# A change to a kernel

A Trainium2 kernel in raw Bass. Each change is traced through the code before it is run; then its result is given, and at the end why.

## The inputs

From the reference program:

~~~python
kernel_name = 'mk_decoder_preln_d1_seqx_r8_259a26'
~~~

The reference program's inputs, by name, type and shape:

~~~text
x: float32 [32, 64, 256]
ctx_2048: float32 [32, 64, 256]
L0_attn_Wq: float32 [256, 256]
L0_attn_Wk: float32 [256, 256]
L0_attn_Wv: float32 [256, 256]
L0_attn_Wo: float32 [256, 256]
L0_xattn_Wq: float32 [256, 256]
L0_xattn_bq: float32 [256]
L0_xattn_Wkv: float32 [256, 512]
L0_xattn_bkv: float32 [512]
L0_xattn_Wp: float32 [256, 256]
L0_xattn_bp: float32 [256]
L0_ffn_gate: float32 [8, 256]
L0_ffn_expert_bias: float32 [8]
L0_ffn_w1: float32 [8, 128, 256]
L0_ffn_w2: float32 [8, 256, 128]
L0_ffn_w3: float32 [8, 128, 256]
L0_ffn_shared_w1: float32 [128, 256]
L0_ffn_shared_w2: float32 [256, 128]
L0_ffn_shared_w3: float32 [128, 256]
~~~

## The kernel

This version passes the check below. Parts that the changes do not touch are left out, as marked.

~~~python
from contextlib import ExitStack
import numpy as np
import concourse.bass as bass
from concourse import mybir
F32 = mybir.dt.float32
BF16 = mybir.dt.bfloat16
F16 = mybir.dt.float16
U16 = mybir.dt.uint16
I32 = mybir.dt.int32
ALU = mybir.AluOpType
ACT = mybir.ActivationFunctionType
AX = mybir.AxisListType
P = 128
D = 256
C = D // P
H = 16
HD = D // H
G = 4
E = 8
EG = 4
F = 128
NTOK = 32 * 64
T = NTOK // P
SEQ = 64
# ... lines 25 to 31 stand in the diff
FOLDED = (1, 2, 5, 6, 9, 10, 13, 14)
LN255 = float(np.log(255.0))
MAGIC = 1.5 * 2.0 ** 23
FLOOR = 1e-8
MARK = 3e38
UNIT = 2.0 ** -24
class Tile:
    def __init__(self, idx):
        self.idx, self.par = idx, idx % 2
    def __add__(self, n):
        return Tile(self.idx + n)
    def starts(self):
        return self.idx == 0
    def exists(self):
        return 0 <= self.idx < T
    def count(self, n, extra=0):
        return self.idx * n + extra
    def due(self, n, extra=0):
        return self.idx * n + extra if self.idx * n + extra > 0 else None
    def pairs(self, n, extra=0):
        return self.idx // 2 * n + extra
def over_tiles(body):
    for t in range(T + 2):
        body(Tile(t))
def layer_kernel(nc, a):
    with ExitStack() as ctx:
        def sb(name, shape, dt=F32):
            return ctx.enter_context(nc.sbuf_tensor(name, shape, dt))
        def sem(name):
            return ctx.enter_context(nc.semaphore(name))
        ident = sb("ident", [P, P])
        ident_bf = sb("ident_bf", [P, P], BF16)
        ident_f16 = sb("ident_f16", [P, P], F16)
# ... lines 65 to 72 left out
        w_xq = sb("w_xq", [P, C, D])
        b_xq = sb("b_xq", [1, D])
        early = sb("early", [P, 4 * D])
        w_kv = early[:].rearrange("p (c n) -> p c n", c=C)
        b_k = sb("b_k", [1, D])
        b_v = sb("b_v", [P, C])
        w_p = sb("w_p", [P, C, D])
        b_p = sb("b_p", [1, D])
        w_gate = sb("w_gate", [P, C, E])
        b_expert = sb("b_expert", [P, E])
        w_s1 = sb("w_s1", [P, C, F])
        w_s3 = sb("w_s3", [P, C, F])
        w_s2 = sb("w_s2", [F, D])
        w_1 = sb("w_1", [P, E, C, F], BF16)
        w_3 = sb("w_3", [P, E, C, F], BF16)
        w_2 = sb("w_2", [F, E, D], BF16)
        v_max = sb("v_max", [P, C])
        v_scale = sb("v_scale", [P, C])
        v_inv = sb("v_inv", [P, C])
        k_scale = sb("k_scale", [P, 2 * H])
        k_inv = sb("k_inv", [P, 2 * H])
        keys = sb("keys", [P, H // 2, NTOK], BF16)
        values = sb("values", [P, T, H // 2, 3, HD], F16)
        def beside_zeros(buf, i, h):
            j = h // G % 2
            return buf[:, i, G * (h // (2 * G)) + h % G, j:j + 2, :].rearrange("p a d -> p (a d)")
        score = sb("score", [P, RING, NTOK])
# ... lines 100 to 113 stand in the diff
        x_two = sb("x_two", [P, D])
        x_out = sb("x_out", [P, D])
        stats = sb("stats", [P, 3, 6])
        mean_var = sb("mean_var", [P, 3, 2])
        var_eps = sb("var_eps", [P, 3])
        rstd = sb("rstd", [P, 3])
        shift = sb("shift", [P, 3])
        normed = sb("normed", [P, 3, D])
        normed_t = sb("normed_t", [P, 3, C, P])
        qk = sb("qk", [P, 2 * H, HD])
        qk_sin = sb("qk_sin", [P, 2 * H, HD])
        qk_rot = sb("qk_rot", [P, 2 * H, HD])
        v_tok = sb("v_tok", [P, HD, H])
        product = sb("product", [P, 2, G, H, HD])
        folded = sb("folded", [P, 2, G, H, HD // 2])
        hs = sb("hs", [P, H, H])
        hs_max = sb("hs_max", [P, H])
        hs_exp = sb("hs_exp", [P, H, H])
        hs_sum = sb("hs_sum", [P, H])
        hs_inv = sb("hs_inv", [P, H])
        ho = sb("ho", [P, H, HD])
        ho_n = sb("ho_n", [P, H, HD])
        ho_t = sb("ho_t", [P, C, P])
        q_inv = sb("q_inv", [P, H])
        q_parts = sb("q_parts", [P, H, 4, HD], BF16)
        sum_inv = sb("sum_inv", [P, H])
        sum_wide = sb("sum_wide", [P, D])
# ... lines 141 to 159 left out
        def key_bank(u):
            return ps_score[:, u % 3 // 2, u % 3 % 2, :]
# ... lines 162 to 165 left out
        def slot(h, i):
            return (h + i) % 2
        ps_score = ctx.enter_context(nc.psum_tensor("ps_score", [P, 2, 2, KEYS], F32))
        ps_pv = ctx.enter_context(nc.psum_tensor("ps_pv", [P, 512], F32))
        bank = {n: ctx.enter_context(nc.psum_tensor(f"ps_{n}", [P, 512], F32)) for n in (5, 6, 7)}
# ... lines 171 to 173 left out
        bank_bf = {n: bank[n][:, :].bitcast(BF16) for n in bank}
# ... lines 175 to 199 left out
        bias_ready = sem("bias_ready")
        prob_ready = sem("prob_ready")
        turn_made = sem("turn_made")
        turn_kept = sem("turn_kept")
        pv_done = sem("pv_done")
        x_loaded = [sem(f"x_loaded{i}") for i in range(2)]
        ln_stat = [sem(f"ln_stat{i}") for i in range(3)]
        ln_scaled = [sem(f"ln_scaled{i}") for i in range(3)]
        ln_done = [sem(f"ln_done{i}") for i in range(3)]
        ln_turned = [sem(f"ln_turned{i}") for i in range(3)]
        ln_kept = [sem(f"ln_kept{i}") for i in range(3)]
        qkv_made = sem("qkv_made")
        qkv_kept = sem("qkv_kept")
        rope_done = sem("rope_done")
        multiplied = sem("multiplied")
        fold_done = sem("fold_done")
        reduced = sem("reduced")
        hs_shift = sem("hs_shift")
        hs_exped = sem("hs_exped")
        hs_summed = sem("hs_summed")
        ho_done = sem("ho_done")
        ho_turned = sem("ho_turned")
        ho_kept = sem("ho_kept")
        ho_projected = sem("ho_projected")
        one_done = sem("one_done")
        xq_made = sem("xq_made")
# ... lines 226 to 231 stand in the diff
        xo_kept = sem("xo_kept")
        xo_done = sem("xo_done")
        xo_projected = sem("xo_projected")
        two_done = sem("two_done")
        gate_made = sem("gate_made")
        shared_made = sem("shared_made")
        gate_exped = sem("gate_exped")
        gate_chain = sem("gate_chain")
        last_chain = sem("last_chain")
        gate_spread = sem("gate_spread")
        gate_kept = sem("gate_kept")
        routed_kept = sem("routed_kept")
        shared_tanhed = sem("shared_tanhed")
        shared_chain = sem("shared_chain")
        hidden_made = sem("hidden_made")
        hidden_tanhed = sem("hidden_tanhed")
        hidden_chain = sem("hidden_chain")
        moe_made = sem("moe_made")
        out_done = sem("out_done")
        stored = sem("stored")
        settled = sem("settled")
        def over(ap, n):
            return ap.unsqueeze(2).to_broadcast([P, ap.shape[1], n])
        block = ctx.enter_context(nc.Block())
        @block.sync
        def _(sp):
            def load_x(t):
# ... lines 259 to 261 left out
                sp.dma_start(x_in[:, t.par, :], a["x"][bass.ds(t.idx, 1)].rearrange("o p d -> (o p) d")
                             ).then_inc(x_loaded[t.par], 16)
# ... lines 264 to 268 left out
            for q in range(T // 4):
                sp.dma_start(cond_t[:, :, KEYS * q:KEYS * q + KEYS], a["cond_t"][q]).then_inc(cond_loaded[q], 16)
# ... lines 271 to 295 left out
        def _(pool):
# ... lines 297 to 299 left out
            pool.memset(values[:, :, :, 1, :].rearrange("p a g d -> p (a g) d"), 0.0).then_inc(zeros_set, 1)
# ... lines 301 to 484 left out
                    score_products(3, a)
                if m.exists() and t.exists():
                    choose(m)
                if a.exists():
                    fold(2, a)
                    fold(3, a)
                    fold_more(2, a)
                    fold_more(3, a)
                if m.exists() and t.exists():
                    route(0, m)
                    route(1, m)
                if a.exists():
                    shift_scores(a)
                    value_products(0, a)
                    value_products(1, a)
                    fold(G, a)
                    fold(G + 1, a)
                    fold_more(G, a)
                    fold_more(G + 1, a)
            def all_scores(t):
                for j in range(0, G, 2):
                    score_products(j, t)
                    score_products(j + 1, t)
                    for i in (j, j + 1):
                        fold(i, t)
                    for i in (j, j + 1):
# ... lines 511 to 516 stand in the diff
            ln_scale(0, second)
            shift_scores(first)
            value_products(0, first)
            value_products(1, first)
            fold(G, first)
            fold(G + 1, first)
            fold_more(G, first)
            fold_more(G + 1, first)
            value_products(2, first)
            value_products(3, first)
            fold(G + 2, first)
            fold(G + 3, first)
            fold_more(G + 2, first)
            fold_more(G + 3, first)
            norm_ho(first)
            rope(second)
            ln_scale(1, first)
            all_scores(second)
            shift_scores(second)
            ln_scale(0, Tile(2))
            value_products(0, second)
            value_products(1, second)
            fold(G, second)
            fold(G + 1, second)
            fold_more(G, second)
            fold_more(G + 1, second)
            over_tiles(body)
        @block.scalar
        def _(act):
            act.wait_ge(qkv_loaded, 16 * 4)
            act.copy(ident_bf[:], ident[:]).then_inc(ident_cast, 1)
            act.copy(ident_f16[:], ident[:]).then_inc(ident_cast, 1)
            def keep_keys(t):
                act.wait_ge(k_turned, t + 1)
                act.copy(keys[:, :, P * t:P * t + P], ps_pv[:, :].bitcast(BF16).rearrange("p (a q) -> p a q", a=H // 2)
                         ).then_inc(keys_ready, 1)
            def high_part_of_keys(u):
# ... lines 554 to 559 left out
                act.copy(k_parts[:, r, :, :, 0, :].rearrange("p a h d -> p (a h) d"),
                         key_bank(u).rearrange("p (h d) -> p h d", d=HD)).then_inc(k_high, 1)
            def middle_part_of_keys(u):
                r = u % 2
                act.wait_ge(k_rested, u + 1)
                act.copy(k_parts[:, r, :, :, 1, :].rearrange("p a h d -> p (a h) d"),
                         key_bank(u).rearrange("p (h d) -> p h d", d=HD)).then_inc(k_mid, 1)
            def bias_values(u):
                act.wait_ge(vt_product, u + 1)
                c, q = u // 4, u % 4
                act.activation(v_t[:, c, KEYS * q:KEYS * q + KEYS], ps_score[:, 1, 1, :], ACT.Identity,
# ... lines 571 to 582 left out
            def keep_values(w):
                act.wait_ge(v_turned, w + 1)
                act.copy(values[:, 4 * w:4 * w + 4, :, 0::2, :].rearrange("p a g j d -> p (a g) j d"),
                         ps_score[:, w // 2, w % 2, :].bitcast(F16).rearrange("p (g j d) -> p g j d", j=2, d=HD)
# ... lines 587 to 595 left out
            def ln_keep(kind, t):
# ... lines 597 to 599 left out
                if kind == 2:
                    if (due := t.due(2)) is not None:
                        act.wait_ge(routed_kept, due)
                act.copy(normed_t[:, kind].rearrange("p c q -> p (c q)"), bank[5][:, 0:D]).then_inc(ln_kept[kind], 1)
            def keep_qkv(i, t):
                act.wait_ge(qkv_made, t.count(2, i + 1))
                if i == 0:
                    if (due := t.due(4)) is not None:
                        act.wait_ge(rope_done, due)
                    act.copy(qk[:].rearrange("p h d -> p (h d)"), bank[6][:, :]).then_inc(qkv_kept, 1)
                else:
                    if (due := t.due(8)) is not None:
                        act.wait_ge(multiplied, due)
                    act.copy(v_tok[:].rearrange("p d h -> p h d"), heads(own_bank(t)[:, 0:D])).then_inc(qkv_kept, 1)
            def head_exp(t):
                act.wait_ge(hs_shift, t.count(2, 2))
                if (due := t.due(2)) is not None:
                    act.wait_ge(hs_summed, due)
                if (due := t.due(8)) is not None:
                    act.wait_ge(multiplied, due)
                act.activation(hs_exp[:], hs[:], ACT.Exp, scale=HD ** -0.5).then_inc(hs_exped, 1)
            def keep_ho(t):
                act.wait_ge(ho_turned, t.count(1, 1))
                if (due := t.due(1)) is not None:
                    act.wait_ge(ho_projected, due)
                act.copy(ho_t[:].rearrange("p c q -> p (c q)"), bank[5][:, 0:D]).then_inc(ho_kept, 1)
            def keep_queries(t):
# ... lines 627 to 633 stand in the diff
                if (due := t.due(H, h - RING + 1)) is not None:
                    act.wait_ge(turn_made, due)
                if h == 2 and t.starts():
                    act.wait_ge(k_split, T // 2)
                if h == 0:
                    if (due := (t + -1).due(1)) is not None:
                        act.wait_ge(sum_inverted, due)
                act.activation(prob[:, s, :].bitcast(U16), score[:, s, :], ACT.Exp,
                               bias=exp_bias[:, s:s + 1], scale=-1.0,
                               accum_out=prob_sum[:, t.par, h:h + 1]).then_inc(prob_ready, 1)
            def keep_turned(h, t):
                act.wait_ge(turn_made, t.count(H, h + 1))
                if t.starts() and h == 0:
# ... lines 647 to 655 stand in the diff
                act.wait_ge(pv_done, t.count(H, H))
                if (due := t.due(1)) is not None:
                    act.wait_ge(xo_done, due)
                act.copy(xo_raw[:].rearrange("p c q -> p (c q)"), ps_pv[:, 0:D]).then_inc(xo_kept, 1)
            def keep_one(t):
                act.wait_ge(ln_stat[1], t.count(2, 1))
                if (due := (t + -1).due(1)) is not None:
                    act.wait_ge(xo_projected, due)
                act.copy(x_one[:, t.par, :], one_bank(t)[:, 0:D]).then_inc(one_done, 1)
            def keep_two(t):
                act.wait_ge(ln_stat[2], t.count(2, 1))
                if (due := t.due(1)) is not None:
                    act.wait_ge(out_done, due)
                act.copy(x_two[:], bank[6][:, 0:D]).then_inc(two_done, 1)
            def gate_exponentials(t):
                act.wait_ge(gate_made, t.count(1, 1))
                if (due := t.due(13, -11)) is not None:
                    act.wait_ge(gate_chain, due)
                act.activation(gate_exp[:], bank[5][:, 0:E], ACT.Exp, scale=-1.0).then_inc(gate_exped, 1)
            def shared_tanhs(t):
                act.wait_ge(shared_made, t.count(1, 1))
                if (due := t.due(2)) is not None:
                    act.wait_ge(shared_chain, due)
                act.activation(shared_tanh[:], bank[7][:, 0:P], ACT.Tanh, scale=0.5).then_inc(shared_tanhed, 1)
            def keep_gates(i, t):
                act.wait_ge(gate_spread, t.count(2, i + 1))
                if (due := t.due(2)) is not None:
                    act.wait_ge(routed_kept, due)
                act.copy(gate_wide[:, EG * i:EG * i + EG, :].rearrange("p e q -> p (e q)"), bank[6 + i][:, :]
                         ).then_inc(gate_kept, 1)
            def hidden_tanh(i, t):
                act.wait_ge(hidden_made, t.count(4, 2 * i + 1))
                if (due := t.due(4, 2 * i)) is not None:
                    act.wait_ge(hidden_chain, due)
                act.activation(tanh[:].rearrange("p e q -> p (e q)"), bank[(5, 7)[i]][:, :], ACT.Tanh, scale=0.5
                               ).then_inc(hidden_tanhed, 1)
            def body(t):
                a, n, m, o = t + 2, t + 1, t + -1, t + -2
                late = 2 if t.starts() else 0
                behind = late // 2
                for h in range(H):
                    if o.exists() and h == 1:
                        hidden_tanh(1, o)
                    if m.exists() and h == 15:
                        hidden_tanh(0, m)
                    if t.starts() and h == 2:
                        head_exp(n)
                    if a.exists():
                        if h == 1 + behind:
                            ln_apply(0, x_in[:, a.par, :], a)
                        if h == 2 + behind:
                            ln_keep(0, a)
                        if h == 4 + behind:
# ... lines 709 to 715 stand in the diff
                    if n.exists() and h == 7 + late:
                        keep_ho(n)
                    if n.exists() and h == 8 + late:
                        keep_one(n)
                    if m.exists():
                        if h == 8:
                            ln_apply(2, x_two[:], m)
                        if h == 9:
                            ln_keep(2, m)
                        if h == 10:
                            gate_exponentials(m)
                    if n.exists():
                        if h == 10 + late:
                            ln_apply(1, x_one[:, n.par, :], n)
                        if h == 11 + late:
                            ln_keep(1, n)
                    if m.exists() and h == 12:
                        shared_tanhs(m)
                    if n.exists() and h == 13 + late:
                        keep_queries(n)
                    if m.exists() and t.exists() and h in (13, 14):
                        keep_gates(h - 13, m)
                    if a.exists() and h == 14:
                        head_exp(a)
                    if h >= TURN and t.exists() and h not in DVE_KEEPS:
                        keep_turned(h - TURN, t)
                    if h < TURN and m.exists() and h not in DVE_KEEPS:
# ... lines 743 to 773 left out
        def _(dve):
# ... lines 775 to 876 left out
            def quantise_queries(t):
# ... lines 878 to 880 left out
                dve.tensor_scalar(q_neg[:, t.par, :], q_max, -HD ** -0.5 / 127.0, -FLOOR, ALU.mult, ALU.min
                                  ).then_inc(q_chain, 1)
                dve.wait_ge(q_chain, t.count(5, 2))
                dve.reciprocal(q_inv[:], q_neg[:, t.par, :]).then_inc(q_chain, 1)
                dve.wait_ge(q_chain, t.count(5, 3))
                dve.scalar_tensor_tensor(out=q_float, in0=heads(bank[6][:, 0:D]), scalar=-HD ** -0.5,
                                         in1=over(q_inv[:], HD), op0=ALU.mult, op1=ALU.mult).then_inc(q_chain, 1)
                dve.wait_ge(q_chain, t.count(5, 4))
                if (due := t.due(1)) is not None:
                    dve.wait_ge(q_turned, due)
                dve.tensor_scalar(q_parts[:, :, 0:3, :], q_float.unsqueeze(2).to_broadcast([P, H, 3, HD]),
                                  MAGIC, MAGIC, ALU.add, ALU.subtract).then_inc(q_chain, 1)
            def keep_scores(h, t):
                s = h % RING
                for i in range(2):
                    dve.wait_ge(score_made, t.count(2 * H, 2 * h + i + 1))
                    if i == 0:
                        if h == 0:
                            dve.wait_ge(vt_product, T // 2)
                            dve.wait_ge(k_product, T // 2)
                        if (due := t.due(H, h - RING + 1)) is not None:
                            dve.wait_ge(prob_ready, due)
                        if h == 0:
                            dve.wait_ge(q_chain, t.count(5, 5))
                    dve.tensor_scalar(score[:, s, HALF * i:HALF * i + HALF], ps_score[:, slot(h, i)].rearrange("p b k -> p (b k)"),
                                      q_neg[:, t.par, h:h + 1], None, ALU.mult, ALU.min,
                                      accum_out=low[:, s, i:i + 1]).then_inc(score_kept, 1)
            def bias(h, t):
                dve.wait_ge(score_kept, t.count(2 * H, 2 * h + 2))
                if (due := t.due(H, h - RING + 1)) is not None:
                    dve.wait_ge(prob_ready, due)
                s = h % RING
                dve.tensor_scalar(exp_bias[:, s:s + 1], low[:, s, 0:1], low[:, s, 1:2], LN255, ALU.min, ALU.add
# ... lines 914 to 922 stand in the diff
                dve.wait_ge(prob_ready, t.count(H, H))
                if (due := t.due(2)) is not None:
                    dve.wait_ge(sum_spread, due)
                dve.reciprocal(sum_inv[:], prob_sum[:, t.par, :]).then_inc(sum_inverted, 1)
            def cross_norm(t):
                dve.wait_ge(sum_turned, t.count(1, 1))
                dve.wait_ge(xo_kept, t.count(1, 1))
                if (due := t.due(1)) is not None:
                    dve.wait_ge(xo_projected, due)
                dve.tensor_tensor(xo_t[:].rearrange("p c q -> p (c q)"), bank[5][:, 0:D],
                                  xo_raw[:].rearrange("p c q -> p (c q)"), ALU.mult).then_inc(xo_done, 1)
            def choose_last(t):
                raised, sig, biased, marked, best = (last_gate[:, i, :] for i in range(5))
                dve.wait_ge(gate_exped, t.count(1, 1))
                dve.tensor_scalar(raised, gate_exp[:], 1.0, None, ALU.add).then_inc(last_chain, 1)
                dve.wait_ge(last_chain, 1)
                dve.reciprocal(sig, raised).then_inc(last_chain, 1)
                dve.wait_ge(last_chain, 2)
                dve.scalar_tensor_tensor(out=biased, in0=sig, scalar=1.0, in1=b_expert[:], op0=ALU.mult, op1=ALU.add
                                         ).then_inc(last_chain, 1)
                dve.wait_ge(last_chain, 3)
                dve.max(best, biased).then_inc(last_chain, 1)
                dve.wait_ge(last_chain, 4)
                dve.memset(best[:, 2:8], -MARK).then_inc(last_chain, 1)
                dve.wait_ge(last_chain, 5)
                dve.match_replace(marked, best, biased, MARK).then_inc(last_chain, 1)
                dve.wait_ge(last_chain, 6)
# ... lines 950 to 986 left out
            def loaded(t):
                dve.wait_ge(x_loaded[t.par], t.pairs(16, 16))
            def body(t):
                a, n, m, o = t + 2, t + 1, t + -1, t + -2
                late = 2 if t.starts() else 0
                for h in range(H):
                    if t.exists():
                        keep_scores(h, t)
                    if a.exists():
                        if h == 0:
                            loaded(a)
                            ln_gather(0, x_in[:, a.par, :], a)
# ... lines 999 to 1106 left out
        def _(pe):
            def product_chunks(out, lhs, rhs, start=True, stop=True):
                for c in range(C):
                    mm = pe.matmul(out, lhs[c], rhs[c], start=start and c == 0, stop=stop and c == C - 1)
                return mm
            def turn_two(out, src):
                for c in range(C):
                    mm = pe.transpose(out[:, P * c:P * c + P], src[:, P * c:P * c + P], ident[:])
                return mm
            pe.wait_ge(qkv_loaded, 16 * 4)
            def key_product(u):
                if u - 2 > 0:
                    pe.wait_ge(k_split, u - 2)
                for i in range(2):
# ... lines 1121 to 1124 left out
                    mm = pe.matmul(o, ones_row[:], b_k[:], start=False, stop=True)
                mm.then_inc(k_product, 1)
            def value_product(u):
# ... lines 1128 to 1130 left out
                product_chunks(ps_score[:, 1, 1, :],
                               [w_kv[:, i, D + P * c:D + P * c + P] for i in range(C)],
                               [cond_t[:, i, KEYS * q:KEYS * q + KEYS] for i in range(C)]).then_inc(vt_product, 1)
            def turn_keys(t):
# ... lines 1135 to 1138 left out
                for j in range(H // 2):
                    mm = pe.transpose(ps_pv[:, :].bitcast(BF16)[:, P * j:P * j + P],
                                      k_parts[:, t // 2 % 2, t % 2, 2 * j:2 * j + 2].rearrange("p h a d -> p (h a d)"),
                                      ident_bf[:])
                mm.then_inc(k_turned, 1)
# ... lines 1144 to 1152 left out
            def turn_values(w):
# ... lines 1154 to 1156 left out
                out = ps_score[:, w // 2, w % 2, :].bitcast(F16)
                for i in range(4):
                    for c in range(C):
                        t = 4 * w + i
                        mm = pe.transpose(out[:, D * i + P * c:D * i + P * c + P], v_tq[:, c, P * t:P * t + P],
                                          ident_f16[:])
                mm.then_inc(v_turned, 1)
# ... lines 1164 to 1171 left out
            def queries_or_keys(i, t):
# ... lines 1173 to 1177 left out
                mm = product_chunks(bank[6][:, D * i:D * i + D], [normed_t[:, 0, c, :] for c in range(C)],
                                    [w_qkv[:, c, D * i:D * i + D] for c in range(C)])
                if i == 1:
                    mm.then_inc(qkv_made, 1)
            def own_values(c, t):
                if t.idx < 2:
                    pe.wait_ge(ln_kept[0], t.count(1, 1))
                mm = pe.matmul(own_bank(t)[:, 0:D], normed_t[:, 0, c, :], w_qkv[:, c, 2 * D:3 * D], start=c == 0,
                               stop=c == C - 1)
                if c == C - 1:
                    mm.then_inc(qkv_made, 1)
            def ho_turn(t):
                pe.wait_ge(ho_done, t.count(1, 1))
                if t.starts():
                    pe.wait_ge(qkv_kept, 4)
                turn_two(bank[5], ho_n[:].rearrange("p h d -> p (h d)")).then_inc(ho_turned, 1)
            def ho_project(t):
                pe.wait_ge(ho_kept, t.count(1, 1))
                if (t + 1).exists():
                    pe.wait_ge(qkv_kept, (t + 1).count(2, 2))
                pe.wait_ge(x_loaded[t.par], t.pairs(16, 16))
                product_chunks(one_bank(t)[:, 0:D], [ho_t[:, c, :] for c in range(C)], [w_o[:, c, :] for c in range(C)],
                               stop=False)
                pe.matmul(one_bank(t)[:, 0:D], ident[:], x_in[:, t.par, :], start=False, stop=True).then_inc(ho_projected, 1)
            def xq(t):
                pe.wait_ge(ln_kept[1], t.count(1, 1))
                if (due := (t + -1).due(1)) is not None:
                    pe.wait_ge(two_done, due)
                product_chunks(bank[6][:, 0:D], [normed_t[:, 1, c, :] for c in range(C)],
                               [w_xq[:, c, :] for c in range(C)], stop=False)
                pe.matmul(bank[6][:, 0:D], ones_row[:], b_xq[:], start=False, stop=True).then_inc(xq_made, 1)
            def q_turn(t):
                pe.wait_ge(q_chain, t.count(5, 5))
                for j in range(H // 2):
                    mm = pe.transpose(bank_bf[5][:, P * j:P * j + P],
                                      q_parts[:, 2 * j:2 * j + 2].rearrange("p h a d -> p (h a d)"), ident_bf[:])
# ... lines 1214 to 1229 stand in the diff
                pe.wait_ge(score_kept, min(t.count(2 * H, 2 * (h + TURN) + 1), T * 2 * H))
                if (due := t.due(H, h - 1)) is not None:
                    pe.wait_ge(turn_kept, due)
                out = ps_score[:, slot(h + TURN, 2)].rearrange("p b k -> p (b k)").bitcast(F16)
                for i in range(T):
# ... lines 1235 to 1250 stand in the diff
            def sum_turn(t):
                pe.wait_ge(sum_spread, t.count(2, 2))
                for c in range(C):
                    mm = pe.transpose(bank[5][:, P * c:P * c + P], sum_wide[:, P * c:P * c + P], ident[:])
                mm.then_inc(sum_turned, 1)
            def xo_project(t):
                pe.wait_ge(xo_done, t.count(1, 1))
                if (t + 3).exists():
                    pe.wait_ge(qkv_kept, (t + 3).count(2, 1))
                if (due := t.due(1)) is not None:
                    pe.wait_ge(out_done, due)
                pe.wait_ge(one_done, t.count(1, 1))
                out = bank[6][:, 0:D]
                product_chunks(out, [xo_t[:, c, :] for c in range(C)], [w_p[:, c, :] for c in range(C)], stop=False)
                pe.matmul(out, ident[:], x_one[:, t.par, :], start=False, stop=False)
                pe.matmul(out, ones_row[:], b_p[:], start=False, stop=True).then_inc(xo_projected, 1)
            def gate_and_shared(i, t):
                xt = [normed_t[:, 2, c, :] for c in range(C)]
                if i == 0:
                    pe.wait_ge(ln_kept[2], t.count(1, 1))
                    product_chunks(bank[5][:, 0:E], xt, [w_gate[:, c, :] for c in range(C)]).then_inc(gate_made, 1)
                    if (t + 2).exists():
                        pe.wait_ge(one_done, (t + 2).count(1, 1))
                    product_chunks(bank[7][:, 0:P], [w_s1[:, c, :] for c in range(C)], xt)
                else:
                    product_chunks(bank[7][:, P:2 * P], [w_s3[:, c, :] for c in range(C)], xt).then_inc(shared_made, 1)
            def spread_gates(i, t):
                if (t + 1).exists():
                    pe.wait_ge(gate_chain, t.count(13, 13))
                else:
                    pe.wait_ge(last_chain, 7)
                pe.wait_ge(two_done, t.count(1, 1))
                if i == 1:
                    pe.wait_ge(shared_chain, t.count(2, 2))
                for e in range(EG):
                    mm = pe.matmul(bank[6 + i][:, P * e:P * e + P], routed_gate[:, EG * i + e:EG * i + e + 1]
                                   .to_broadcast([P, P]), ident[:], start=True, stop=True)
                mm.then_inc(gate_spread, 1)
            def experts(i, j, t):
                b = ((5, 6), (7, 5))[i][j]
                pe.wait_ge(routed_kept, t.count(2, i + 1))
                if i == 0 and j == 0:
# ... lines 1293 to 1299 stand in the diff
                for e in range(EG):
                    mm = product_chunks(bank[b][:, P * e:P * e + P], [w[:, EG * i + e, c, :] for c in range(C)],
                                        [routed_t[:, EG * i + e, c, :] for c in range(C)])
                mm.then_inc(hidden_made, 1)
            def experts_out(t):
                pe.wait_ge(shared_chain, t.count(2, 2))
                pe.wait_ge(hidden_chain, t.count(4, 2))
                out = bank[6][:, 0:D]
                pe.matmul(out, shared_h[:], w_s2[:], start=True, stop=False)
                for e in range(E):
                    if e == EG:
                        pe.wait_ge(hidden_chain, t.count(4, 4))
                    mm = pe.matmul(out, expert_h[:, e, :], w_2[:, e, :], start=False, stop=(e == E - 1))
                mm.then_inc(moe_made, 1)
            def body(t):
                a, n, m, o = t + 2, t + 1, t + -1, t + -2
                late = 2 if t.starts() else 0
                behind = late // 2
                for h in range(H):
                    if t.starts() and h == 0:
                        pe.wait_ge(keys_ready, T)
                        pe.wait_ge(values_ready, 2)
                    if t.exists():
# ... lines 1323 to 1333 stand in the diff
                    if t.exists():
                        scores(h, 1, t)
                    if o.exists():
                        if h < 2:
                            experts(1, h, o)
                        if h == 2:
                            experts_out(o)
                    if a.exists():
                        if h == 2 + behind:
                            ln_turn(0, a)
                        if h - behind in (3, 4):
                            queries_or_keys(h - behind - 3, a)
                        if h in (5, 7):
                            own_values((h - 5) // 2, a)
                    if m.exists():
                        if h == 5:
                            sum_turn(m)
                        if h == 6:
                            xo_project(m)
                    if n.exists():
                        if h == 7 + late:
                            ho_turn(n)
                        if h == 8 + late:
                            ho_project(n)
                    if m.exists():
                        if h == 9:
                            ln_turn(2, m)
# ... lines 1361 to 1410 left out
def kernel(x, ctx_2048, L0_attn_Wq, L0_attn_Wk, L0_attn_Wv, L0_attn_Wo, L0_xattn_Wq, L0_xattn_bq,
           L0_xattn_Wkv, L0_xattn_bkv, L0_xattn_Wp, L0_xattn_bp, L0_ffn_gate, L0_ffn_expert_bias,
           L0_ffn_w1, L0_ffn_w2, L0_ffn_w3, L0_ffn_shared_w1, L0_ffn_shared_w2, L0_ffn_shared_w3):
    import concourse.bacc as bacc
# ... lines 1415 to 1423 left out
    inv = (1.0 / np.float32(10000.0) ** (np.arange(0, HD, 2, dtype=np.float32) / HD)).astype(np.float32)
    ang = pos[:, None] * inv[None, :]
    cos = np.repeat(np.cos(ang), 2, axis=1).astype(np.float32)
    sin = np.stack([-np.sin(ang), np.sin(ang)], axis=2).reshape(P, HD).astype(np.float32)
    arrays = {
        "x": np.asarray(x).reshape(T, P, D),
        "cond_t": np.asarray(ctx_2048).reshape(T // 4, KEYS, C, P).transpose(0, 3, 2, 1),
        "w_qkv": chunked(np.concatenate([np.asarray(w).T for w in (L0_attn_Wq, L0_attn_Wk, L0_attn_Wv)], axis=1)),
        "w_o": chunked(np.asarray(L0_attn_Wo).T),
        "w_xq": chunked(L0_xattn_Wq),
        "b_xq": np.asarray(L0_xattn_bq).reshape(1, D),
        "w_kv": chunked(np.concatenate([w_kv[:, :D], w_kv[:, D:][:, turned]], axis=1)),
        "b_k": b_kv[:D].reshape(1, D),
        "b_v": b_kv[D:][turned].reshape(C, P).T,
        "w_p": chunked(np.asarray(L0_xattn_Wp)[turned]),
        "b_p": np.asarray(L0_xattn_bp).reshape(1, D),
        "w_gate": chunked(np.asarray(L0_ffn_gate).T),
        "b_expert": np.broadcast_to(np.asarray(L0_ffn_expert_bias).reshape(1, E), (P, E)),
        "w_1": experts_in(L0_ffn_w1),
        "w_3": experts_in(L0_ffn_w3),
        "w_2": np.asarray(L0_ffn_w2).transpose(2, 0, 1),
        "w_s1": chunked(np.asarray(L0_ffn_shared_w1).T),
        "w_s3": chunked(np.asarray(L0_ffn_shared_w3).T),
        "w_s2": np.asarray(L0_ffn_shared_w2).T,
        "rope_cos": cos,
        "rope_sin": sin,
        "ident": np.eye(P, dtype=np.float32),
# ... lines 1451 to 1457 stand in the diff
    r = run_bass_kernel_spmd(nc, [{f"in_{n}": v for n, v in arrays.items()}], core_ids=[0])
    return r.results[0]["out_0"].reshape(32, SEQ, D)
~~~

## The check

Each version is built for the chip and then run in the instruction-level simulator with its race detector on. The run must end, and the outputs must be finite and agree with the reference within bounds. A version can fail by a data race, a semaphore race, a deadlock, NaN or inf, wrong values, a read of memory that it has not written, or a refusal by the build. The simulator fills memory that was never written with NaN and refuses most reads of bytes that still belong to an earlier tile.

## Change 1, to the kernel above

~~~diff
--- before.py
+++ after.py
@@ -25,7 +25,8 @@
 KEYS = 512
 HALF = NTOK // 2
 RING = 4
-LAG = 4
+KEPT = 6
+LAG = 6
 TURN = 2
 DVE_KEEPS = (2, 5, 7, 10)
 EPS = 1e-5
@@ -100,14 +101,14 @@
         low = sb("low", [P, RING, 2])
         exp_bias = sb("exp_bias", [P, RING])
         prob = sb("prob", [P, RING, NTOK], F16)
-        prob_t = sb("prob_t", [P, RING, T, P], F16)
+        prob_t = sb("prob_t", [P, KEPT, T, P], F16)
         assert RING == 4
         cond_t = score[:, 0:2, :]
         v_t = score[:, 2:4, :]
         v_tq = prob_t[:, 0:2].rearrange("p r a b -> p r (a b)")
         w_stage = prob_t[:, 2:4].rearrange("p r a b -> p (r a b)").bitcast(F32).rearrange("p (e n) -> p e n", e=E)
         prob_sum = sb("prob_sum", [P, 2, H])
-        queries = sb("queries", [P, 2, H // 2, P], BF16)
+        queries = sb("queries", [P, 2, H // 2, 2, P], BF16)
         q_neg = sb("q_neg", [P, 2, H])
         x_in = sb("x_in", [P, 2, D])
         x_one = sb("x_one", [P, 2, D])
@@ -226,6 +227,7 @@
         q_chain = sem("q_chain")
         q_turned = sem("q_turned")
         q_kept = sem("q_kept")
+        rows_cleared = sem("rows_cleared")
         sum_inverted = sem("sum_inverted")
         sum_spread = sem("sum_spread")
         sum_turned = sem("sum_turned")
@@ -511,6 +513,7 @@
                         fold_more(i, t)
             first, second = Tile(0), Tile(1)
             ln_scale(0, first)
+            pool.memset(queries[:].rearrange("p r a j q -> p (r a j q)").bitcast(F32), 0.0).then_inc(rows_cleared, 1)
             pool.wait_ge(qkv_loaded, 16 * 4)
             rope(first)
             all_scores(first)
@@ -627,7 +630,12 @@
                 act.wait_ge(q_turned, t.count(1, 1))
                 if (due := (t + -1).due(2 * H)) is not None:
                     act.wait_ge(score_made, due)
-                act.copy(queries[:, t.par].rearrange("p a q -> p (a q)"), bank_bf[5]).then_inc(q_kept, 1)
+                if t.starts():
+                    act.wait_ge(rows_cleared, 1)
+                for j in range(2):
+                    rows = slice(P // 2 * j, P // 2 * j + P // 2)
+                    act.copy(queries[rows, t.par, :, j, :], bank_bf[5][rows, :].rearrange("p (a q) -> p a q", q=P)
+                             ).then_inc(q_kept, 1)
             def exp_head(h, t):
                 s = h % RING
                 act.wait_ge(bias_ready, t.count(H, h + 1))
@@ -647,9 +655,9 @@
                     act.wait_ge(v_turned, T // 4)
                 if t.starts() and h == 2:
                     act.wait_ge(stage_cast, 3)
-                if (due := t.due(H, h - RING + 1)) is not None:
+                if (due := t.due(H, h - KEPT + 1)) is not None:
                     act.wait_ge(pv_done, due)
-                act.copy(prob_t[:, h % RING].rearrange("p k q -> p (k q)").bitcast(I32),
+                act.copy(prob_t[:, t.count(H, h) % KEPT].rearrange("p k q -> p (k q)").bitcast(I32),
                          ps_score[:, slot(h + TURN, 2)].rearrange("p b k -> p (b k)").bitcast(I32)
                          ).then_inc(turn_kept, 1)
             def keep_xo(t):
@@ -709,7 +717,7 @@
                             keep_qkv(0, a)
                         if h == 7:
                             keep_qkv(1, a)
-                    if m.exists() and h == 2:
+                    if m.exists() and h == 4:
                         keep_xo(m)
                     if m.exists() and h == 6:
                         keep_two(m)
@@ -914,9 +922,9 @@
                                   ).then_inc(bias_ready, 1)
             def keep_turned(h, t):
                 dve.wait_ge(turn_made, t.count(H, h + 1))
-                if (due := t.due(H, h - RING + 1)) is not None:
+                if (due := t.due(H, h - KEPT + 1)) is not None:
                     dve.wait_ge(pv_done, due)
-                dve.tensor_copy(prob_t[:, h % RING].rearrange("p k q -> p (k q)").bitcast(I32),
+                dve.tensor_copy(prob_t[:, t.count(H, h) % KEPT].rearrange("p k q -> p (k q)").bitcast(I32),
                                 ps_score[:, slot(h + TURN, 2)].rearrange("p b k -> p (b k)").bitcast(I32)
                                 ).then_inc(turn_kept, 1)
             def cross_sum(t):
@@ -1214,16 +1222,15 @@
                 mm.then_inc(q_turned, 1)
             def scores(h, i, t):
                 if h == 0:
-                    pe.wait_ge(q_kept, t.count(1, 1))
+                    pe.wait_ge(q_kept, t.count(2, 2))
                 if (due := t.due(2 * H, 2 * h + (0 if i == 0 else -1))) is not None:
                     pe.wait_ge(score_kept, due)
                 if i == 1 and (due := t.due(H, h - TURN)) is not None:
                     pe.wait_ge(turn_kept, due)
-                rows = slice(P // 2 * (h % 2), P // 2 * (h % 2) + 3 * HD)
                 for b in range(2):
                     k0 = HALF * i + KEYS * b
-                    mm = pe.matmul(ps_score[:, slot(h, i), b, :], queries[rows, t.par, h // 2, :],
-                                   keys[rows, h // 2, k0:k0 + KEYS], start=True, stop=True)
+                    mm = pe.matmul(ps_score[:, slot(h, i), b, :], queries[:, t.par, h // 2, h % 2, :],
+                                   keys[:, h // 2, k0:k0 + KEYS], start=True, stop=True)
                 mm.then_inc(score_made, 1)
             def turn(h, t):
                 pe.wait_ge(prob_ready, t.count(H, h + 1))
@@ -1235,16 +1242,16 @@
                     mm = pe.transpose(out[:, P * i:P * i + P], prob[:, h % RING, P * i:P * i + P], ident_f16[:])
                 mm.then_inc(turn_made, 1)
             def times_values(h, t):
-                pe.wait_ge(turn_kept, t.count(H, h + 2))
+                pe.wait_ge(turn_kept, t.count(H, h + G))
                 if h == 0:
                     if (due := t.due(1)) is not None:
                         pe.wait_ge(xo_kept, due)
                 first, last = h // G % 2 == 0, h // G % 2 == 1
                 cols = slice(P * (h // (2 * G)), P * (h // (2 * G)) + P)
-                out = [ps_pv[2 * HD * (i % G):2 * HD * (i % G) + 2 * HD, cols] for i in (h, h + 1)]
+                out = [ps_pv[2 * HD * (i % G):2 * HD * (i % G) + 2 * HD, cols] for i in range(h, h + G)]
                 for i in range(T):
-                    for j in range(2):
-                        mm = pe.matmul(out[j], beside_zeros(values, i, h + j), prob_t[:, (h + j) % RING, i, :],
+                    for j in range(G):
+                        mm = pe.matmul(out[j], beside_zeros(values, i, h + j), prob_t[:, t.count(H, h + j) % KEPT, i, :],
                                        start=(i == 0 and first), stop=(i == T - 1 and last))
                         if i == T - 1:
                             mm.then_inc(pv_done, 1)
@@ -1293,7 +1300,7 @@
                     if t.starts():
                         pe.wait_ge(stage_cast, 3)
                     if (t + 2).exists():
-                        pe.wait_ge(q_kept, (t + 2).count(1, 1))
+                        pe.wait_ge(q_kept, (t + 2).count(2, 2))
                 if i == 1 and j == 1:
                     pe.wait_ge(hidden_chain, t.count(4, 2))
                 w = (w_1, w_3)[j]
@@ -1323,11 +1330,11 @@
                         scores(h, 0, t)
                     if t.starts() and h == 0:
                         pe.wait_ge(values_ready, T // 4)
-                    if t.starts() and h == LAG + 1:
+                    if t.starts() and h == G:
                         pe.wait_ge(zeros_set, 1)
-                    if h > LAG and h % 2 == 1 and t.exists():
+                    if h > LAG and h % G == G - 1 and t.exists():
                         times_values(h - LAG - 1, t)
-                    if h < LAG and h % 2 == 1 and m.exists():
+                    if h < LAG and h % G == G - 1 and m.exists():
                         times_values(H + h - LAG - 1, m)
                     if o.exists() and h == 0:
                         experts(0, 1, o)
@@ -1451,7 +1458,7 @@
         "earlier": np.broadcast_to(np.tril(np.ones((E, E), np.float32), -1), (P, E, E)),
     }
     arrays = {n: np.ascontiguousarray(v) for n, v in arrays.items()}
-    nc = bacc.Bacc("TRN2", target_bir_lowering=False, num_devices=1)
+    nc = bacc.Bacc("TRN2", target_bir_lowering=False, num_devices=1, dynamic_dma_scratch_size=8192)
     aps = {n: nc.dram_tensor(f"in_{n}", v.shape, F32, kind="ExternalInput").ap() for n, v in arrays.items()}
     aps["out"] = nc.dram_tensor("out_0", (T, P, D), F32, kind="ExternalOutput").ap()
     layer_kernel(nc, aps)
~~~

### Trace

1. Hunks in order.
 - Constants: `KEPT = 6`, `LAG` 4→6.
 - `prob_t` goes from 4 to 6 slots. `queries` becomes `[P, 2, H // 2, 2, P]`.
 - New semaphore `rows_cleared`; a Pool `memset` over all of `queries`.
 - `keep_queries`: two half-partition copies, two `q_kept` increments per tile.
 - Both `keep_turned`: wait on `pv_done` with KEPT, slot `t.count(H, h) % KEPT`.
 - `keep_xo(m)` moves from h=2 to h=4 on ScalarE.
 - `scores`: `q_kept` count 2 per tile, contraction over 128 rows.
 - `times_values`: four heads per call, wait `turn_kept` h+G; `experts` waits for the doubled `q_kept`.
 - PE loop: `zeros_set` wait at h=4; `times_values` at h%4==3.
 - Builder: `dynamic_dma_scratch_size=8192`.

2. Coverage of heads. For tile t, `h > LAG and h % G == G - 1` gives h=7, 11, 15, hence `times_values` of 0, 4, 8. In the next body `h < LAG` gives h=3, hence 16+3−6−1=12. Groups 0, 4, 8, 12 are all run once. For body t=T, m=T−1 still exists, so the last group runs. The `zeros_set` wait at h=4 comes before the first group at h=7.

3. Ring of six. Global head g=16t+h uses slot g%6. The guard is `t.due(H, h - KEPT + 1)`, so pv_done ≥ g−5, which is exactly the completion of head g−6, the previous holder. `pv_done` increments come in head order on PE (j=0..3 at i=T−1), and the Trainium skill's TensorE page says matmuls complete in program order. Because 16 is not divisible by 6, a plain `h % KEPT` would break across tiles; both writers and the reader use `t.count(H, ...) % KEPT`. Tile 1 head 0 is g=16, slot 4, last held by g=10; the guard is 11. This agrees.

4. Can the ring deadlock? Head 6 is kept at h=8 and needs pv 1, from PE h=7. That group waits for `turn_kept` 4, met by head 3 kept at h=5. Head 10 at h=12 needs pv 5, from PE h=11, which needs head 7, kept at h=9. Head 14 at h=0 of the next body needs pv 9, from PE h=15, which needs head 11, kept at h=13. Next tile head 2 at h=4 needs pv 16t−3, so 13 of the former tile, from PE h=3, which needs head 15, kept at h=1. Every producer lies earlier than its consumer. No cycle.

5. Could `turn_kept` be met by the wrong increment, since ScalarE and VectorE both increment it? At PE h=7 the wait is 16t+4. At h=6 `scores(6, 1, t)` already waited for `t.due(H, 4)`, the same value. The printed part of the loop before `scores(h, 1, t)` has no `turn`, and turn(4) needs head 6's first half, kept only after `scores(6, 0, t)`. At h=11 the value 8 was waited for by scores(10,1); at h=3 the value 16(m+1) equals that of scores(2,1,t). For t=T it is the full total. The new waits add no ambiguity.

6. PSUM in `times_values`. `out` for i in h..h+3 starts at partitions 0, 32, 64, 96: four quadrants, one column group each. Four accumulation chains are open at once in one bank. The PSUM page says that groups in different quadrants of a bank are independent. Group 0 starts, group 4 accumulates on the same columns (`first` false, `last` true); group 8 starts columns 128:256, clearing only bits, and columns 0:128 are finished by then. `beside_zeros` uses h//G%2, constant inside a group. Correct.

7. `keep_xo` at h=4. It waits for pv_done 16(m+1), now supplied at PE h=3. Then `xo_kept` frees `ps_pv` for `times_values(0, t)` at PE h=7. Before h=3 PE needs scores up to head 2 kept and the early turns, none of which depends on ScalarE's h=4. `cross_norm` needs `sum_turned`, produced at PE h=5, and that needs `scores(5, 1)` with `turn_kept` 3, whose head 2 comes right after `keep_xo` at h=4. The place of `cross_norm` on VectorE is left out; its existing dependency on PE h=5 already puts it behind ScalarE's h=4.

8. The start of `prob_t`. `v_tq` holds slots 0:2 and `w_stage` slots 2:4. Tile 0 heads 0..3 still land on slots 0..3 as before, and heads 4, 5 move to fresh slots 4, 5. Head 2 waits for `stage_cast` on ScalarE; head 0 is VectorE's (h=2 in `DVE_KEEPS`) behind turn 0, which PE issues after `values_ready`. Head 3 is VectorE's (h=5), with its printed guard only `turn_made` 4. Is slot 3 newly exposed? Its overwriting head and the guards on it are not altered: due is −2 now and 0 before, so neither waits.

9. The cleared rows. The memset covers 2·8·2·128=4096 bf16, 2048 fp32 words per partition, in SBUF: legal on GpSimd. ScalarE at tile 0 waits for `rows_cleared` 1 before its first copy; its later copies follow in FIFO order. PE waits for `q_kept` 2t+2, so the clear is ordered through ScalarE. Copies write rows 0:64 of j=0 and 64:128 of j=1, starting at partitions 0 and 64, from a bf16 PSUM view, which the PSUM page allows for reads. The other halves stay zero for ever, in both parities.

10. Reuse of `queries[par]`: the `score_made` wait of (t−1)·32 covers tile t−2. Bank 5 reuse: `experts` waits for (t+2).count(2, 2), and `scores(0,0)` waits for 2t+2. One ScalarE queue increments `q_kept`, so the count is exact. Whether an unprinted line still waits for the old count is not visible.

11. Full contraction. Head h even takes rows 0:64 of its queries times keys rows 0:64, plus zeros times the odd head's keys. Formerly only 48 rows per head, `3 * HD`, entered. Rows 48:64 and 112:128 are now read: part 3 of `q_parts` and of `k_parts`. `quantise_queries` writes only `q_parts[:, :, 0:3, :]`. The memset of `queries` does not help there, because the copy overwrites the 64 rows including those 16. Who writes part 3?

12. Following that: no printed line writes part 3 of `q_parts`, nor part 3 of `k_parts`; printed ones write 0 and 1. Their set-up is left out. `q_turn` already transposes all four parts (`2 * j:2 * j + 2` with a), and `turn_keys` does too; the base then copied all 128 rows on ScalarE. Unwritten bytes would have been NaN moving through PE and ScalarE, and the check counts NaN on the way. This indicates that part 3 is written, most naturally with zero, but the deciding lines are unseen. This remains the main risk: NaN, or wrong values if both parts are nonzero.

13. Space. `prob_t` grows 8192 bytes and `queries` 4096, total 12288; the scratch drops from 16 KiB to 8192, giving back 8192. Net growth is 4096 bytes per partition. Printed buffers come to about 203,000 bytes and several declarations are left out, so the total cannot be formed. No printed DMA is issued from GpSimd, so the smaller scratch has no printed user; HWDGE keeps no ring in SBUF.

14. Weighing. Ring, groups, counts and moved keep are consistent. The riskiest new access is the matmul over rows 48:64 and 112:128; the existing whole-width transposes through `ps_pv` and bank 5 favour their being initialised, without proving zero. Next is space, which cannot be formed. The forecast is a pass, with NaN through part 3 as the leading alternative.

Verdict before the run: it passes the check (chance of passing: 77 in 100).

### Result

The version passed the check. It also gave the right result on a Trainium2 chip.

## Why change 1 passed

A near version failed with a data race:

~~~text
RaceCondition: Single-core race (core 0)
WRITE(prob_t) without proper synchronization with prior op READ(prob_t) which is PE instruction #829, but this WRITE is only synchronized with PE instructions through #826.
Prior Instruction I-10549 :  PE Matmult wait:S[turn_kept]>=16 out=[dt.float32@ps_pv_set+128:[[512, 32], [1, 128]]] in=[dt.float16@prob_t_set:[[12288, 128], [1, 128]], dt.float16@values_set+208:[[6144, 128], [1, 32]]] start_tensor_calc=False stop_tensor_calc=False tile_size=(128, 32) tile_position=(0, 0) 
[cut]
~~~

From that version to this one (the hunks that bear on the fault; 6 others are left out):

~~~diff
--- before.py
+++ after.py
@@ -651,5 +658,5 @@
                 if (due := t.due(H, h - KEPT + 1)) is not None:
                     act.wait_ge(pv_done, due)
-                act.copy(prob_t[:, h % KEPT].rearrange("p k q -> p (k q)").bitcast(I32),
+                act.copy(prob_t[:, t.count(H, h) % KEPT].rearrange("p k q -> p (k q)").bitcast(I32),
                          ps_score[:, slot(h + TURN, 2)].rearrange("p b k -> p (b k)").bitcast(I32)
                          ).then_inc(turn_kept, 1)
@@ -918,5 +925,5 @@
                 if (due := t.due(H, h - KEPT + 1)) is not None:
                     dve.wait_ge(pv_done, due)
-                dve.tensor_copy(prob_t[:, h % KEPT].rearrange("p k q -> p (k q)").bitcast(I32),
+                dve.tensor_copy(prob_t[:, t.count(H, h) % KEPT].rearrange("p k q -> p (k q)").bitcast(I32),
                                 ps_score[:, slot(h + TURN, 2)].rearrange("p b k -> p (b k)").bitcast(I32)
                                 ).then_inc(turn_kept, 1)
@@ -1246,5 +1252,5 @@
                 for i in range(T):
                     for j in range(G):
-                        mm = pe.matmul(out[j], beside_zeros(values, i, h + j), prob_t[:, (h + j) % KEPT, i, :],
+                        mm = pe.matmul(out[j], beside_zeros(values, i, h + j), prob_t[:, t.count(H, h + j) % KEPT, i, :],
                                        start=(i == 0 and first), stop=(i == T - 1 and last))
                         if i == T - 1:
~~~

The easiest place to break is the six-slot ring, because 16 heads per tile are not a multiple of six. Both `keep_turned` functions wait for `t.due(H, h - KEPT + 1)`. For global head g=16t+h this is `pv_done` ≥ g−5, which completes head g−6. That is the slot's last reader only if slots are counted across tiles, as `prob_t[:, t.count(H, h) % KEPT]` does in both writers and `t.count(H, h + j) % KEPT` in `times_values`. Head 0 of tile 1 (g=16) then takes slot 4, last held by head 10; the wait is for 11.

The near version had `h % KEPT`. There, head 0 of tile 1 took slot 0, whose last holder was head 12 of tile 0. The wait for 11 covers heads 0 to 10 only, while head 12 needs 13.

The message names a read that waits for `turn_kept`≥16, at `prob_t` offset 0 and `ps_pv` offset 128 with tile position (0, 0): head 12 of tile 0, slot 0. The writing instruction is cut; likely it is the `keep_turned` copy of head 0 in tile 1.

The rule comes from the code: the wait must count the reader that last held the same slot.

The trace in hindsight. The forecast was right. Step 3 decided it: it named the break of a plain `h % KEPT` across tiles and closed it with guard 11 against slot 4's old head, g=10. The near version's message shows that very fault.

Step 13 is false in "about 203,000 bytes": the printed `sb` buffers after the change sum to about 195,700 bytes per partition. Its growth figures (8192, 4096, net 4096) hold.

Steps 8, 10, 12 and 13 rested partly on left-out lines; step 12 guessed that part 3 of `q_parts` and `k_parts` is written. The pass settles, for this run, that rows 48:64 and 112:128 did no harm and that space suffices. Who writes part 3 remains unprinted.

To carry over. When a ring's slot count no longer divides the items per tile, check that every writer and reader indexes by the running count, and that the reuse wait covers the last reader of that same slot, with the first heads of tile 1 worked in numbers.
